# A change to a kernel

A Trainium2 kernel in Tile for eight cores. Each change is traced through the code before it is run; then its result is given, and at the end why.

## The inputs

From the reference program:

~~~python
kernel_name = 'mk_xattn_ffn_d2_seqx_r4_2d5f15'
~~~

The reference program's inputs, by name, type and shape, before any split over the cores:

~~~text
x: bfloat16 [8, 112, 1024]
ctx_4096: bfloat16 [8, 375, 1024]
mask_BxSxS2_ff0: bfloat16 [8, 112, 375]
L0_xattn_Wq: bfloat16 [1024, 1024]
L0_xattn_bq: bfloat16 [1024]
L0_xattn_Wk: bfloat16 [1024, 1024]
L0_xattn_bk: bfloat16 [1024]
L0_ffn_A: bfloat16 [4, 16, 1024]
L0_ffn_B: bfloat16 [4, 1024, 16]
L0_ffn_Wr: bfloat16 [4, 1024]
L1_xattn_wq: bfloat16 [1024, 4096]
L1_xattn_wk: bfloat16 [1024, 1024]
L1_xattn_wv: bfloat16 [1024, 1024]
L1_xattn_wo: bfloat16 [4096, 1024]
L1_ffn_route_w: bfloat16 [8, 1024]
L1_ffn_A: bfloat16 [8, 16, 1024]
L1_ffn_Bw: bfloat16 [8, 1024, 16]
~~~

## The kernel

This version passes the check below. Lines that stand in the diff are not repeated here, as marked.

~~~python
import ml_dtypes
import numpy as np
import concourse.bass as bass
from concourse import mybir
from concourse.libnrt import PhysicalAddress, get_dma_mask_from_physical, logical_to_physical_core_id
F32 = mybir.dt.float32
BF16 = mybir.dt.bfloat16
ACT = mybir.ActivationFunctionType
ALU = mybir.AluOpType
AX = mybir.AxisListType
T = 112
S = 375
PC = 125
NC = 3
D = 1024
KD = 8
HQ = 32
HKV = 8
DK = 128
EPS = 1e-5
NEG = -3.0e38
def input_shard_spec():
    allc = ("core_a", "core_b", "hbm")
    return {
        "x": (allc, None, None),
        "ctx_4096": (allc, None, None),
        "mask_BxSxS2_ff0": (allc, None, None),
        "L0_xattn_Wq": (None, ("core_a", "core_b")),
        "L0_xattn_Wk": (None, "hbm"),
    }
def _rope_tables():
    inv = 1.0 / 10000.0 ** (np.arange(0, DK, 2, dtype=np.float32) / DK)
    ang = np.arange(S, dtype=np.float32)[None, :] * inv[:, None]
    cos = np.concatenate([np.cos(ang), np.cos(ang)], axis=0)
    sin = np.concatenate([-np.sin(ang), np.sin(ang)], axis=0)
    return cos.astype(ml_dtypes.bfloat16), sin.astype(ml_dtypes.bfloat16)
def kernel(tc, ins, outs):
    nc = tc.nc
    out = outs[0]
    cos_np, sin_np = _rope_tables()
    consts_d = nc.inline_tensor(np.concatenate([np.eye(128).astype(ml_dtypes.bfloat16), cos_np, sin_np], axis=1), name="consts_c")
    import contextlib
    with contextlib.ExitStack() as es:
        const = es.enter_context(tc.sbuf_pool(name="const", bufs=1))
        wpool = es.enter_context(tc.sbuf_pool(name="wpool", bufs=1))
        work = es.enter_context(tc.sbuf_pool(name="work", bufs=1))
        rot_ = es.enter_context(tc.sbuf_pool(name="rot", bufs=2))
        small = es.enter_context(tc.sbuf_pool(name="small", bufs=4))
        es.enter_context(tc.manual_schedule(engines={mybir.EngineType.PE, mybir.EngineType.SP}))
        psum = es.enter_context(tc.psum_pool(name="psum", bufs=1))
        def ps(tag, bufs, shape=None, dtype=F32):
# ... lines 52 to 63 stand in the diff
        wq_in = ins["L1_xattn_wq"][:, :].rearrange("(k p) n -> p k n", p=128)
        wo_in = ins["L1_xattn_wo"][:, :].rearrange("(h p) n -> p h n", p=128)
# ... lines 66 to 74 stand in the diff
        for h in range(2):
# ... lines 76 to 95 stand in the diff
        def rsqrt(a):
            nc.scalar.activation(out=a, in_=a, func=ACT.Ln)
            nc.scalar.activation(out=a, in_=a, func=ACT.Exp, scale=-0.5)
        def ln_stats(src):
            st = small.tile([T, 2, nc.vector.BN_STATS_DIM], F32, name="st", tag="st")
            for h in range(2):
                nc.vector.bn_stats(out=st[:, h, :], in_=src[:, h * 512:(h + 1) * 512])
            mv = small.tile([T, 2], F32, name="mv", tag="mv")
            nc.vector.bn_aggr(out=mv[:], in_=st[:])
            rs = small.tile([T, 1], F32, name="rs", tag="rs")
            nc.vector.tensor_scalar(out=rs[:], in0=mv[:, 1:2], scalar1=EPS, scalar2=None, op0=ALU.add)
            rsqrt(rs[:])
            ln = rot_.tile([T, D], BF16, name="ln", tag="ln")
            for h in range(2):
                nc.vector.tensor_scalar(out=ln[:, h * 512:(h + 1) * 512], in0=src[:, h * 512:(h + 1) * 512],
                                        scalar1=mv[:, 0:1], scalar2=rs[:, 0:1], op0=ALU.subtract, op1=ALU.mult)
            return ln
        def ln_T(ln, tag):
            lt = work.tile([128, KD, T], BF16, name=tag)
            tp = ps("tp", 2, [128, KD, 128], BF16)
            for h in range(2):
                for k in range(h * 4, h * 4 + 4):
                    nc.tensor.transpose(tp[:, k, 0:T], ln[:, k * 128:(k + 1) * 128], ident[0:T, 0:T])
            nc.vector.tensor_copy(out=lt[:], in_=tp[:, :, 0:T])
            return lt
        def rope(dst, src, width, tab, cs, sn, eng):
            rt = rot_.tile([128, 512], BF16, name="rt", tag="rt")
            nc.scalar.copy(out=rt[0:64, 0:width], in_=src[64:128, 0:width])
            nc.scalar.copy(out=rt[64:128, 0:width], in_=src[0:64, 0:width])
            nc.vector.tensor_tensor(out=dst, in0=tab(src[:, 0:width], None), in1=tab(None, cs), op=ALU.mult)
            t2 = rot_.tile([128, 512], BF16, name="t2", tag="t2")
            eng.tensor_tensor(out=tab(t2[:, 0:width], None), in0=tab(rt[:, 0:width], None), in1=tab(None, sn), op=ALU.mult)
            nc.vector.tensor_tensor(out=dst, in0=dst, in1=tab(t2[:, 0:width], None), op=ALU.add)
# ... lines 129 to 157 stand in the diff
                nc.tensor.matmul(pm[kk][:, h * 256:(h + 1) * 256], wq0[:, k, kk * 128:(kk + 1) * 128],
# ... lines 159 to 178 stand in the diff
            inc = cc.remote_dma_broadcast_einops(mall[:], msl[:], remote_sem=recv, repeat="R p f -> S p R f")
# ... lines 180 to 192 stand in the diff
            nc.sync.dma_start(out=t[:], in_=wq_in[:, :, g * 512:(g + 1) * 512])
            wq_t.append(t)
        def load_wo(g):
# ... lines 196 to 214 stand in the diff
        bt0f = bt0[:].rearrange("e p j -> e (p j)")
        b1p = const.tile([128, 8, 128], BF16, name="b1p")
        nc.gpsimd.tensor_copy(out=b1p[:].rearrange("p j (e r) -> p e j r", e=8), in_=b1[:])
        bt1 = const.tile([128, 128, KD], BF16, name="bt1")
        bt1f = bt1[:].rearrange("e p j -> e (p j)")
        def bt0_T():
            tp = ps("tp", 2, [128, KD, 128], BF16)
            for j in range(8):
                nc.tensor.transpose(tp[0:64, j, :], b0p[:, j, :], ident)
            nc.scalar.mul(out=bt0[:].rearrange("e p j -> e j p"), in_=tp[0:64, :, :], mul=4.0)
        at1 = const.tile([128, KD, 137], BF16, name="at1")
        csn = const.tile([T, 136], F32, name="csn")
        def at1_T():
            tp = ps("tp", 2, [128, KD, 128], BF16)
            for k in range(KD):
                nc.tensor.transpose(tp[:, k, :], a1[:, k * 128:(k + 1) * 128], ident)
            nc.scalar.copy(out=at1[:, :, 0:128], in_=tp[:])
        def rw1_T():
            tp = ps("tp", 2, [128, KD, 128], BF16)
            for k in range(KD):
                nc.tensor.transpose(tp[:, k, 0:8], rw1[:, k * 128:(k + 1) * 128], ident[0:8, 0:8])
            nc.scalar.copy(out=at1[:, :, 128:136], in_=tp[:, :, 0:8])
            nc.vector.memset(at1[:, :, 136:137], 1.0 / D)
        def bt1_T():
            tp = ps("tp", 2, [128, KD, 128], BF16)
            for j in range(8):
                nc.tensor.transpose(tp[:, j, :], b1p[:, j, :], ident)
            nc.scalar.copy(out=bt1[:].rearrange("e p j -> e j p"), in_=tp[:])
        def colsum():
            p = ps("s", 2)
# ... lines 245 to 266 stand in the diff
                if part == 1:
                    nc.scalar.copy(out=vv[:, c, h * 512:(h + 1) * 512], in_=p[0:PC, :])
            return go
        for h in range(2):
# ... lines 271 to 280 stand in the diff
        q0T = work.tile([128, KD, T], BF16, name="q0T")
        for h in range(2):
            p = ps("s", 2, [128, 4, T])
            for j in range(4):
                for k in range(KD):
                    col = (k % 2) * 512 + j * 128
                    nc.tensor.matmul(p[:, j, :], mall[:, (k // 2) * 2 + h, col:col + 128], lt0[:, k, :], start=k == 0, stop=k == KD - 1)
            nc.vector.tensor_tensor(out=q0T[:, h * 4:(h + 1) * 4, :], in0=p[:], in1=qb[:, h * 4:(h + 1) * 4].unsqueeze(2).to_broadcast([128, 4, T]), op=ALU.add)
        accs = [ps("acc", 2, [128, 4, T]), ps("acc", 2, [128, 4, T])]
        for k in range(KD):
            nc.tensor.matmul(accs[k // 4][:, k % 4, :], xs[:, k * 128:(k + 1) * 128], ident[0:T, 0:T], start=k % 4 == 0, stop=False)
        p = ps("s", 2)
        for j in range(KD):
            nc.tensor.matmul(p[0:T, 0:S], q0T[:, j, :], ct[:, j, :], start=j == 0, stop=j == KD - 1)
        nm = small.tile([T, 1], F32, name="nm", tag="nm")
        nc.vector.tensor_reduce(out=nm[:], in_=p[0:T, 0:S], axis=AX.X, op=ALU.max, negate=True)
        sc0 = 1.0 / 32.0
        nc.vector.tensor_scalar(out=nm[:], in0=nm[:], scalar1=sc0, scalar2=None, op0=ALU.mult)
        pr = rot_.tile([T, S], BF16, name="pr", tag="pr", bufs=8)
        sm = small.tile([T, 1], F32, name="sm", tag="sm", bufs=8)
        nc.scalar.activation(out=pr[:], in_=p[0:T, 0:S], func=ACT.Exp, bias=nm[:, 0:1], scale=sc0, accum_out=sm[:])
# ... lines 302 to 346 stand in the diff
        nc.scalar.activation(out=ge[:], in_=lg[:, 0:4], func=ACT.Exp, bias=ntop[:, 0:1], scale=rs[:, 0:1])
        gs = work.tile([T, 1], F32, name="gs")
        gate = work.tile([T, 4], F32, name="gate")
        nc.vector.scalar_tensor_tensor(out=gate[:], in0=lg[:, 0:4], scalar=top[:, 1:2], in1=ge[:],
                                       op0=ALU.is_ge, op1=ALU.mult, accum_out=gs[:])
        nc.vector.reciprocal(out=gs[:], in_=gs[:])
        nc.vector.tensor_scalar(out=gate[:], in0=gate[:], scalar1=gs[:, 0:1], scalar2=rs[:, 0:1], op0=ALU.mult, op1=ALU.mult)
# ... lines 354 to 360 stand in the diff
        nc.vector.tensor_copy(out=gmT[:], in_=tp[0:64, 0, 0:T])
        for k in range(KD):
            nc.tensor.matmul(accs[k // 4][:, k % 4, :], bt0f[:, k * 128:(k + 1) * 128], gmT[:], start=False, stop=k % 4 == 3, skip_group_check=True)
        xT, sq = evac_sq("b")
# ... lines 365 to 379 stand in the diff
        nc.vector.scalar_tensor_tensor(out=rsb[:], in0=p2[:, 0:T], scalar=EPS, in1=m2[:], op0=ALU.add, op1=ALU.subtract)
        rsqrt(rsb[:])
        cosq = work.tile([128, T], BF16, name="cosq")
        nc.vector.tensor_tensor(out=cosq[:], in0=cos[:, 0:T], in1=rsb[:], op=ALU.mult)
        sinq = work.tile([128, T], BF16, name="sinq")
        nc.vector.tensor_tensor(out=sinq[:], in0=sin[:, 0:T], in1=rsb[:], op=ALU.mult)
        filler(2)
        msk = const.tile([T, S], F32, name="msk")
        nc.gpsimd.tensor_scalar(out=msk[:], in0=mask[:], scalar1=float(np.sqrt(DK)), scalar2=None, op0=ALU.mult)
        isq = float(1.0 / np.sqrt(DK))
        def tab(a, t):
            if t is None:
                return a.rearrange("p (h t) -> p h t", h=4)
            return t[:, 0:T].unsqueeze(1).to_broadcast([128, 4, T])
        qT, oT = {}, {}
        def q_parts(g):
            box = []
            def part(i):
                def go():
                    if i == 0:
# ... lines 400 to 406 stand in the diff
                        rope(qT[g][:], p, 4 * T, tab, cosq, sinq, nc.gpsimd if g else nc.vector)
                return go
            return [part(i) for i in range(4)]
        def wo_mm(g, i, k, last=False):
            nc.tensor.matmul(accs[k // 4][:, k % 4, :], wo_t[g][:, i, k * 128:(k + 1) * 128], oT[g][:, i * T:(i + 1) * T],
                             start=False, stop=last, skip_group_check=True)
        def wo_parts(g):
# ... lines 414 to 419 stand in the diff
            nc.tensor.matmul(s[0:T, 0:S], qT[g][:, i, :], kT[g][:], start=True, stop=True)
            nmx = small.tile([T, 1], F32, name="nmx", tag="nmx", bufs=8)
            nc.vector.tensor_tensor_reduce(out=s[0:T, 0:S], in0=s[0:T, 0:S], in1=msk[:], scale=-isq, scalar=3.0e38,
                                           op0=ALU.add, op1=ALU.min, accum_out=nmx[:])
            pr = rot_.tile([T, S], BF16, name="pr", tag="pr", bufs=8)
            sm = small.tile([T, 1], F32, name="sm", tag="sm", bufs=8)
            nc.scalar.activation(out=pr[:], in_=s[0:T, 0:S], func=ACT.Exp, bias=nmx[:, 0:1], scale=-1.0, accum_out=sm[:])
            rc = small.tile([T, 1], F32, name="rc", tag="rc", bufs=8)
            nc.vector.reciprocal(out=rc[:], in_=sm[:])
            nc.vector.tensor_scalar(out=pr[:], in0=pr[:], scalar1=rc[:, 0:1], scalar2=None, op0=ALU.mult)
            prs[g, i] = pr
        def t_chunk(g, c):
            if c == 0:
                pT[g] = rot_.tile([PC, NC, 4 * T], BF16, name="pT", tag="pT")
            tp = ps("tp", 2, [128, 1024], BF16)
            for i in range(4):
                nc.tensor.transpose(tp[0:PC, i * T:(i + 1) * T], prs[g, i][:, c * PC:(c + 1) * PC], ident[0:T, 0:T])
            if c == 1:
                nc.vector.tensor_copy(out=pT[g][:, c, :], in_=tp[0:PC, 0:4 * T])
            else:
                nc.scalar.copy(out=pT[g][:, c, :], in_=tp[0:PC, 0:4 * T])
        def av(g):
            o = ps("proj", 2)
            for c in range(NC):
                nc.tensor.matmul(o[:, 0:4 * T], vv[:, c, g * 128:(g + 1) * 128], pT[g][:, c, :], start=c == 0, stop=c == NC - 1)
            oT[g] = rot_.tile([128, 4 * T], BF16, name="oT", tag="oT", bufs=3)
            nc.scalar.copy(out=oT[g][:], in_=o[:, 0:4 * T])
        wo_queue = [f for g in range(HKV - 1) for f in wo_parts(g)]
        def wo(n):
            for _ in range(n):
                wo_queue.pop(0)()
        plan = {2: (0, 1, 1, 1), 3: (0, 1, 1, 1), 4: (0, 1, 1, 1), 5: (0, 1, 1, 1), 6: (1, 2, 2, 1), 7: (1, 2, 1, 1)}
        for g in range(HKV):
# ... lines 453 to 473 stand in the diff
        wo(1)
        t_chunk(g, 2)
        wo(1)
        av(g)
        wo(len(wo_queue))
        for b in range(2):
            for i in range(4):
                for k in range(b * 4, b * 4 + 4):
                    wo_mm(g, i, k, last=i == 3 and k % 4 == 3)
# ... lines 483 to 493 stand in the diff
        top1 = work.tile([T, 1], F32, name="top1")
        nc.vector.tensor_reduce(out=top1[:], in_=mu[:, 128:136], axis=AX.X, op=ALU.max)
        nv = work.tile([T, 1], F32, name="nv")
        m2c = work.tile([T, 1], F32, name="m2c")
        nc.scalar.activation(out=m2c[:], in_=st2, func=ACT.Square)
        nc.vector.scalar_tensor_tensor(out=nv[:], in0=p2[0:T, 0:1], scalar=EPS, in1=m2c[:], op0=ALU.add, op1=ALU.subtract)
        nc.vector.reciprocal(out=nv[:], in_=nv[:])
        gate1 = work.tile([T, 8], F32, name="gate1")
        nc.vector.scalar_tensor_tensor(out=gate1[:], in0=mu[:, 128:136], scalar=top1[:, 0:1], in1=mu[:, 128:136], op0=ALU.is_ge, op1=ALU.mult)
        gm1 = work.tile([T, 8, 16], BF16, name="gm1")
        nc.vector.scalar_tensor_tensor(out=gm1[:], in0=mu[:, 0:128].rearrange("t (e r) -> t e r", r=16), scalar=nv[:, 0:1],
# ... lines 505 to 511 stand in the diff
        nc.vector.tensor_copy(out=gmT1[:], in_=tp[:, 0, 0:T])
        with tc.collective(replica_groups=[list(range(8))], shared_outs=[e[:] for e in every], sems=4) as cc:
            for h in range(2):
                nc.tensor.matmul(y[h][0:T, :], gmT1[:], bt1f[:, h * 512:(h + 1) * 512], start=False, stop=True)
                for q in range(2):
                    if h:
                        nc.vector.tensor_copy(out=mine[2 * h + q][:], in_=y[h][0:T, q * 256:(q + 1) * 256])
                    else:
                        nc.scalar.copy(out=mine[2 * h + q][:], in_=y[h][0:T, q * 256:(q + 1) * 256])
            for arm in tc.SwitchCoreId([mybir.EngineType.Pool, mybir.EngineType.SP], n=256):
                rank = arm.logical % 8
                root = logical_to_physical_core_id(arm.logical - rank, arm.node_id_4, trn_type="TRN2")
                pa = PhysicalAddress.from_phys(root)
                masks = [get_dma_mask_from_physical(logical_to_physical_core_id(arm.logical - rank + r, arm.node_id_4, trn_type="TRN2"), root)
                         for r in range(8)]
                if rank == 0:
                    cc.wait_entry_barrier(synchronizes=[e[:] for e in every])
                    for h in range(4):
                        cc.wait_inc(cc.sems[h], sum(bin(m).count("1") for m in masks[1:]), acquire=[every[h][:]])
                    for h in range(4):
                        nc.sync.dma_start(out=out[0, :, h * 256:(h + 1) * 256], in_=mine[h][:])
                        nc.sync.dma_start(out=out[1:8, :, h * 256:(h + 1) * 256].rearrange("b t d -> t b d"), in_=every[h][:])
                else:
                    for h in range(4):
                        cc.remote_dma(every[h][:, rank - 1, :], mine[h][:], remote_sem=cc.sems[h],
                                      pid=pa.pnc, routing_id=pa.rid, dma_engine_mask=masks[rank])
~~~

## The check

Each version is built for the chip and then run in the instruction-level simulator with its race detector on. The run must end, and the outputs must be finite and agree with the reference within bounds. A version can fail by a data race, a semaphore race, a deadlock, NaN or inf, wrong values, a read of memory that it has not written, or a refusal by the build. The simulator fills memory that was never written with NaN and refuses most reads of bytes that still belong to an earlier tile. Tile gives a tile its slot at its first write; tiles of one tag take their slots in the order in which the code first writes them, while other ready work may be reordered; a deadlock over slots is found when the kernel is built.

## Change 1, to the kernel above

~~~diff
--- before.py
+++ after.py
@@ -52,12 +52,9 @@
             return psum.tile(shape or [128, 512], dtype, name=tag, tag=tag, bufs=bufs)
         nc.scalar.preload_act_table_set("natural_log_exp_and_others")
         consts = const.tile([128, 128 + 2 * S], BF16, name="consts")
-        nc.scalar.dma_start(out=consts[:], in_=consts_d[:, :])
         ident, cos, sin = consts[:, 0:128], consts[:, 128:128 + S], consts[:, 128 + S:]
         ctx = const.tile([PC, NC, D], BF16, name="ctx")
         cin = ins["ctx_4096"][0].rearrange("(c p) d -> p c d", p=PC)
-        for c in range(NC):
-            nc.sync.dma_start(out=ctx[:, c, :], in_=cin[:, c, :])
         xs = const.tile([T, D], BF16, name="xs")
         wk_in = ins["L1_xattn_wk"][:, :].rearrange("(k p) n -> p k n", p=128)
         wv_in = ins["L1_xattn_wv"][:, :].rearrange("(k p) n -> p k n", p=128)
@@ -66,9 +63,6 @@
         wk0_in = ins["L0_xattn_Wk"][:, :].rearrange("(k p) n -> p k n", p=128)
         def wtile():
             return wpool.tile([128, KD, 512], BF16, name="w", tag="w", bufs=10)
-        wk_t = [wtile(), wtile()]
-        nc.sync.dma_start(out=wk_t[0][:, :, 0:256], in_=wk_in[:, :, 0:256])
-        nc.sync.dma_start(out=xs[:], in_=ins["x"][0])
         wq0 = wpool.tile([128, KD, 256], BF16, name="wq0")
         nc.sync.dma_start(out=wq0[:], in_=ins["L0_xattn_Wq"][:, :].rearrange("(k p) n -> p k n", p=128))
         wk0 = wtile()
@@ -76,20 +70,14 @@
             nc.sync.dma_start(out=wk0[:, :, h * 256:(h + 1) * 256], in_=wk0_in[:, :, h * 256:(h + 1) * 256])
         bqr = const.tile([KD, 128], BF16, name="bqr")
         nc.sync.dma_start(out=bqr[:], in_=ins["L0_xattn_bq"][:].rearrange("(k p) -> k p", p=128))
+        nc.sync.dma_start(out=consts[:], in_=consts_d[:, :])
+        for c in range(NC):
+            nc.sync.dma_start(out=ctx[:, c, :], in_=cin[:, c, :])
+        wk_t = [wtile(), wtile()]
+        nc.sync.dma_start(out=wk_t[0][:, :, 0:256], in_=wk_in[:, :, 0:256])
+        nc.sync.dma_start(out=xs[:], in_=ins["x"][0])
         nc.sync.dma_start(out=wk_t[0][:, :, 256:512], in_=wk_in[:, :, 256:512])
-        nc.sync.dma_start(out=wk_t[1][:], in_=wk_in[:, :, 512:1024])
-        ar0 = const.tile([68, D], BF16, name="ar0")
-        nc.sync.dma_start(out=ar0[0:64, :], in_=ins["L0_ffn_A"][:, :, :].rearrange("e r f -> (e r) f"))
-        nc.sync.dma_start(out=ar0[64:68, :], in_=ins["L0_ffn_Wr"][:, :])
-        b0 = const.tile([128, 4, 8, 16], BF16, name="b0")
-        nc.sync.dma_start(out=b0[:], in_=ins["L0_ffn_B"][:, :, :].rearrange("e (p j) r -> p e j r", p=128))
-        a1 = const.tile([128, D], BF16, name="a1")
-        nc.sync.dma_start(out=a1[:], in_=ins["L1_ffn_A"][:, :, :].rearrange("e r f -> (e r) f"))
-        rw1 = const.tile([8, D], BF16, name="rw1")
-        nc.sync.dma_start(out=rw1[:], in_=ins["L1_ffn_route_w"][:, :])
-        b1 = const.tile([128, 8, 8, 16], BF16, name="b1")
-        nc.sync.dma_start(out=b1[:], in_=ins["L1_ffn_Bw"][:, :, :].rearrange("e (p j) r -> p e j r", p=128))
-        ones = const.tile([128, 128], BF16, name="ones")
+        ones = const.tile([128, 512], BF16, name="ones")
         nc.vector.memset(ones[:], 1.0)
         inv_d = const.tile([128, 128], BF16, name="inv_d")
         nc.vector.memset(inv_d[:], 1.0 / D)
@@ -129,29 +117,10 @@
         def warm(n):
             p = ps("s", 2)
             for _ in range(n):
-                nc.tensor.matmul(p[:, 0:128], ones[:], ones[:], start=True, stop=True)
-        warm(28)
-        ct = const.tile([128, KD, S], BF16, name="ct")
-        for c in range(NC):
-            tp = ps("tp", 2, [128, KD, 128], BF16)
-            for k in range(KD):
-                nc.tensor.transpose(tp[:, k, 0:PC], ctx[:, c, k * 128:(k + 1) * 128], ident[0:PC, 0:PC])
-            if c == 1:
-                nc.vector.tensor_copy(out=ct[:, :, c * PC:(c + 1) * PC], in_=tp[:, :, 0:PC])
-            else:
-                nc.scalar.copy(out=ct[:, :, c * PC:(c + 1) * PC], in_=tp[:, :, 0:PC])
-        ln = ln_stats(xs)
-        warm(16)
-        kT = [const.tile([128, S], BF16, name=f"kT{g}") for g in range(HKV)]
-        def k_proj(g):
-            p = ps("proj", 2)
-            for k in range(KD):
-                nc.tensor.matmul(p[:, 0:S], wk_t[g // 4][:, k, (g % 4) * 128:(g % 4 + 1) * 128], ct[:, k, :], start=k == 0, stop=k == KD - 1)
-            rope(kT[g][:], p, S, lambda a, t: a if t is None else t, cos, sin, nc.vector)
-        k_proj(0)
-        k_proj(1)
+                nc.tensor.matmul(p[:], ones[:, 0:128], ones[:], start=True, stop=True)
         NM = 2 * 512 + 4
         msl = work.tile([128, NM], BF16, name="msl")
+        warm(20)
         pm = [ps("proj", 2), ps("proj", 2)]
         def m_block(h, kk):
             for k in range(KD):
@@ -159,20 +128,19 @@
                                  wk0[:, k, h * 256:(h + 1) * 256], start=k == 0, stop=k == KD - 1)
         m_block(0, 0)
         m_block(0, 1)
-        lt0 = ln_T(ln, "lt0")
+        m_block(1, 0)
+        nc.scalar.copy(out=msl[:, 0:512], in_=pm[0][:])
         tp = ps("tp", 2, [128, KD, 128], BF16)
         nc.tensor.transpose(tp[:, 0, 0:KD], bqr[:], ident[0:KD, 0:KD])
         bq = const.tile([128, KD], BF16, name="bq")
         nc.vector.tensor_copy(out=bq[:], in_=tp[:, 0, 0:KD])
-        m_block(1, 0)
-        nc.scalar.copy(out=msl[:, 0:512], in_=pm[0][:])
+        m_block(1, 1)
+        nc.scalar.copy(out=msl[:, 512:1024], in_=pm[1][:])
         pb = ps("s", 2)
         for j in range(4):
             for k in range(KD):
                 nc.tensor.matmul(pb[:, j:j + 1], wk0[:, k, j * 128:(j + 1) * 128], bq[:, k:k + 1], start=k == 0, stop=k == KD - 1)
         nc.vector.tensor_copy(out=msl[:, 1024:1028], in_=pb[:, 0:4])
-        m_block(1, 1)
-        nc.scalar.copy(out=msl[:, 512:1024], in_=pm[1][:])
         mall = work.tile([128, 8, NM], BF16, name="mall", tag="big")
         with tc.collective(replica_groups=[list(range(8))], shared_outs=[mall[:]], sems=1) as cc:
             (recv,) = cc.sems
@@ -180,13 +148,23 @@
             cc.wait_inc(recv, inc, acquire=[mall[:]])
         every = [work.tile([T, 7, 256], BF16, name=f"every{h}") for h in range(4)]
         mine = [work.tile([T, 256], BF16, name=f"mine{h}") for h in range(4)]
+        ar0 = const.tile([68, D], BF16, name="ar0")
+        nc.vector.tensor_copy(out=ar0[0:1, 0:1], in_=msl[0:1, 1024:1025])
+        nc.sync.dma_start(out=ar0[0:64, :], in_=ins["L0_ffn_A"][:, :, :].rearrange("e r f -> (e r) f"))
+        nc.sync.dma_start(out=ar0[64:68, :], in_=ins["L0_ffn_Wr"][:, :])
+        b0 = const.tile([128, 4, 8, 16], BF16, name="b0")
+        nc.sync.dma_start(out=b0[:], in_=ins["L0_ffn_B"][:, :, :].rearrange("e (p j) r -> p e j r", p=128))
+        for h in range(2):
+            nc.sync.dma_start(out=wk_t[1][:, :, h * 256:(h + 1) * 256], in_=wk_in[:, :, 512 + h * 256:768 + h * 256])
         wv_t = [wtile(), wtile()]
-        nc.vector.tensor_copy(out=wv_t[0][0:1, 0, 0:1], in_=msl[0:1, 1023:1024])
-        nc.sync.dma_start(out=wv_t[0][:, :, 0:256], in_=wv_in[:, :, 0:256])
-        nc.sync.dma_start(out=wv_t[0][:, :, 256:512], in_=wv_in[:, :, 256:512])
+        for h in range(2):
+            nc.sync.dma_start(out=wv_t[0][:, :, h * 256:(h + 1) * 256], in_=wv_in[:, :, h * 256:(h + 1) * 256])
         nc.sync.dma_start(out=wv_t[1][:], in_=wv_in[:, :, 512:1024])
         mask = const.tile([T, S], BF16, name="mask")
         nc.sync.dma_start(out=mask[:], in_=ins["mask_BxSxS2_ff0"][0])
+        a1 = const.tile([128, D], BF16, name="a1")
+        rw1 = const.tile([8, D], BF16, name="rw1")
+        b1 = const.tile([128, 8, 8, 16], BF16, name="b1")
         wq_t, wo_t = [], []
         def load_wq(g):
             t = wtile()
@@ -196,19 +174,48 @@
             t = wtile()[:].rearrange("p (h a) n -> p h (a n)", a=2)
             nc.sync.dma_start(out=t, in_=wo_in[:, g * 4:(g + 1) * 4, :])
             wo_t.append(t)
-        load_wq(0); load_wq(1); load_wq(2)
+        load_wq(0); load_wq(1)
+        nc.sync.dma_start(out=a1[:], in_=ins["L1_ffn_A"][:, :, :].rearrange("e r f -> (e r) f"))
+        nc.sync.dma_start(out=rw1[:], in_=ins["L1_ffn_route_w"][:, :])
+        load_wq(2)
+        nc.sync.dma_start(out=b1[:], in_=ins["L1_ffn_Bw"][:, :, :].rearrange("e (p j) r -> p e j r", p=128))
         for g in range(3, HKV):
             load_wo(g - 3); load_wq(g)
         for g in range(HKV - 3, HKV):
             load_wo(g)
-        for g in range(2, 6):
-            k_proj(g)
+        ct = const.tile([128, KD, S], BF16, name="ct")
+        for c in range(NC):
+            tp = ps("tp", 2, [128, KD, 128], BF16)
+            for k in range(KD):
+                nc.tensor.transpose(tp[:, k, 0:PC], ctx[:, c, k * 128:(k + 1) * 128], ident[0:PC, 0:PC])
+            if c == 1:
+                nc.vector.tensor_copy(out=ct[:, :, c * PC:(c + 1) * PC], in_=tp[:, :, 0:PC])
+            else:
+                nc.scalar.copy(out=ct[:, :, c * PC:(c + 1) * PC], in_=tp[:, :, 0:PC])
+        kT = [const.tile([128, S], BF16, name=f"kT{g}") for g in range(HKV)]
+        def k_proj(g, tag="proj"):
+            p = ps(tag, 2)
+            for k in range(KD):
+                nc.tensor.matmul(p[:, 0:S], wk_t[g // 4][:, k, (g % 4) * 128:(g % 4 + 1) * 128], ct[:, k, :], start=k == 0, stop=k == KD - 1)
+            rope(kT[g][:], p, S, lambda a, t: a if t is None else t, cos, sin, nc.vector if g < 4 else nc.gpsimd)
+        k_proj(0)
+        k_proj(1)
+        lt0 = ln_T(ln_stats(xs), "lt0")
+        k_proj(2)
+        k_proj(3)
         at0 = const.tile([128, KD, 69], BF16, name="at0")
-        tp = ps("tp", 2, [128, KD, 128], BF16)
-        for k in range(KD):
-            nc.tensor.transpose(tp[:, k, 0:68], ar0[:, k * 128:(k + 1) * 128], ident[0:68, 0:68])
-        nc.scalar.copy(out=at0[:, :, 0:68], in_=tp[:, :, 0:68])
-        nc.vector.memset(at0[:, :, 68:69], 1.0 / D)
+        csn0 = const.tile([T, 68], F32, name="csn0")
+        def at0_T():
+            tp = ps("tp", 2, [128, KD, 128], BF16)
+            for k in range(KD):
+                nc.tensor.transpose(tp[:, k, 0:68], ar0[:, k * 128:(k + 1) * 128], ident[0:68, 0:68])
+            nc.scalar.copy(out=at0[:, :, 0:68], in_=tp[:, :, 0:68])
+            nc.vector.memset(at0[:, :, 68:69], 1.0 / D)
+        def colsum0():
+            p = ps("s", 2)
+            for k in range(KD):
+                nc.tensor.matmul(p[0:T, 0:68], ones[:, 0:T], at0[:, k, 0:68], start=k == 0, stop=k == KD - 1)
+            nc.scalar.mul(out=csn0[:], in_=p[0:T, 0:68], mul=-1.0)
         b0p = const.tile([128, 8, 64], BF16, name="b0p")
         nc.gpsimd.tensor_copy(out=b0p[:].rearrange("p j (e r) -> p e j r", e=4), in_=b0[:])
         bt0 = const.tile([64, 128, KD], BF16, name="bt0")
@@ -245,22 +252,12 @@
             for k in range(KD):
                 nc.tensor.matmul(p[0:T, 0:136], ones[:, 0:T], at1[:, k, 0:136], start=k == 0, stop=k == KD - 1)
             nc.scalar.mul(out=csn[:], in_=p[0:T, 0:136], mul=-1.0)
-        at1_T()
-        rw1_T()
-        bt0_T()
-        bt1_T()
-        colsum()
-        csn0 = const.tile([T, 68], F32, name="csn0")
-        p = ps("s", 2)
-        for k in range(KD):
-            nc.tensor.matmul(p[0:T, 0:68], ones[:, 0:T], at0[:, k, 0:68], start=k == 0, stop=k == KD - 1)
-        nc.scalar.mul(out=csn0[:], in_=p[0:T, 0:68], mul=-1.0)
         vv = const.tile([PC, NC, D], BF16, name="vv")
         fill = []
         def v_half(h, c, part, box):
-            def go():
+            def go(tag="proj"):
                 if part == 0:
-                    box.append(ps("proj", 2))
+                    box.append(ps(tag, 2))
                 p = box[0]
                 for k in range(part * 4, part * 4 + 4):
                     nc.tensor.matmul(p[0:PC, :], ct[:, k, c * PC:(c + 1) * PC], wv_t[h][:, k, :], start=k == 0, stop=k == KD - 1)
@@ -271,10 +268,10 @@
             for c in range(NC):
                 box = []
                 fill += [v_half(h, c, 0, box), v_half(h, c, 1, box)]
-        def filler(n):
+        def filler(n, tag="proj"):
             for _ in range(n):
                 if fill:
-                    fill.pop(0)()
+                    fill.pop(0)(tag)
         qb = work.tile([128, KD], F32, name="qb")
         for h in range(2):
             nc.gpsimd.tensor_copy(out=qb[:, h * 4:(h + 1) * 4], in_=mall[:, h, 1024:1028])
@@ -302,45 +299,46 @@
         rc = small.tile([T, 1], F32, name="rc", tag="rc", bufs=8)
         nc.vector.reciprocal(out=rc[:], in_=sm[:])
         nc.vector.tensor_scalar(out=pr[:], in0=pr[:], scalar1=rc[:, 0:1], scalar2=None, op0=ALU.mult)
-        filler(2)
+        at0_T()
+        k_proj(4)
         tp = ps("tp", 2, [128, KD, 128], BF16)
         for c in range(NC):
             nc.tensor.transpose(tp[0:PC, c, 0:T], pr[:, c * PC:(c + 1) * PC], ident[0:T, 0:T])
         prT = work.tile([PC, NC, T], BF16, name="prT")
         nc.vector.tensor_copy(out=prT[:], in_=tp[0:PC, 0:NC, 0:T])
-        filler(1)
+        colsum0()
+        bt0_T()
         for k in range(KD):
             for c in range(NC):
                 nc.tensor.matmul(accs[k // 4][:, k % 4, :], ctx[:, c, k * 128:(k + 1) * 128], prT[:, c, :], start=False, stop=c == NC - 1 and k % 4 == 3)
         def evac_sq(tag):
-            xT = work.tile([128, KD, T], BF16, name="xT" + tag, tag="xT")
-            sq = work.tile([128, KD, T], BF16, name="sq" + tag, tag="sq")
-            for b in range(2):
-                nc.vector.tensor_copy(out=xT[:, b * 4:(b + 1) * 4, :], in_=accs[b][:])
-                nc.scalar.activation(out=sq[:, b * 4:(b + 1) * 4, :], in_=accs[b][:], func=ACT.Square)
+            xT = [work.tile([128, 4, T], BF16, name=f"xT{tag}{b}", tag=f"xT{b}") for b in range(2)]
+            sq = [work.tile([128, 4, T], BF16, name=f"sq{tag}{b}", tag=f"sq{b}") for b in range(2)]
+            nc.vector.tensor_copy(out=xT[0][:], in_=accs[0][:])
+            nc.vector.tensor_tensor(out=sq[0][:], in0=xT[0][:], in1=xT[0][:], op=ALU.mult)
+            nc.scalar.copy(out=xT[1][:], in_=accs[1][:])
+            nc.scalar.activation(out=sq[1][:], in_=accs[1][:], func=ACT.Square)
             return xT, sq
         xT, sq = evac_sq("a")
-        filler(1)
+        k_proj(5)
         p = ps("s", 2)
         p2 = ps("s", 2)
-        for b in range(2):
-            for k in range(b * 4, b * 4 + 4):
-                nc.tensor.matmul(p[0:T, 0:69], xT[:, k, :], at0[:, k, :], start=k == 0, stop=k == KD - 1)
-            for k in range(b * 4, b * 4 + 4):
-                nc.tensor.matmul(p2[0:T, 0:1], sq[:, k, :], inv_d[:, 0:1], start=k == 0, stop=k == KD - 1)
-        mn = work.tile([T, 1], F32, name="mn")
-        nc.vector.tensor_copy(out=mn[:], in_=p[0:T, 68:69])
-        rs = work.tile([T, 1], F32, name="rs0")
-        nc.vector.scalar_tensor_tensor(out=rs[:], in0=mn[:], scalar=mn[:, 0:1], in1=p2[0:T, 0:1], op0=ALU.mult, op1=ALU.subtract)
-        nc.vector.tensor_scalar(out=rs[:], in0=rs[:], scalar1=-1.0, scalar2=EPS, op0=ALU.mult, op1=ALU.add)
-        rsqrt(rs[:])
+        for k in range(KD):
+            nc.tensor.matmul(p[0:T, 0:69], xT[k // 4][:, k % 4, :], at0[:, k, :], start=k == 0, stop=k == KD - 1)
+        for k in range(KD):
+            nc.tensor.matmul(p2[0:T, 0:1], sq[k // 4][:, k % 4, :], inv_d[:, 0:1], start=k == 0, stop=k == KD - 1)
+        mn = p[0:T, 68:69]
         lg = work.tile([T, 8], F32, name="lg")
         nc.vector.memset(lg[:], NEG)
-        nc.vector.scalar_tensor_tensor(out=lg[:, 0:4], in0=csn0[:, 64:68], scalar=mn[:, 0:1], in1=p[0:T, 64:68], op0=ALU.mult, op1=ALU.add)
+        nc.vector.scalar_tensor_tensor(out=lg[:, 0:4], in0=csn0[:, 64:68], scalar=mn, in1=p[0:T, 64:68], op0=ALU.mult, op1=ALU.add)
         top = work.tile([T, 8], F32, name="top")
         nc.vector.max(out=top[:], in_=lg[:])
+        rs = work.tile([T, 1], F32, name="rs0")
+        nc.scalar.activation(out=rs[:], in_=mn, func=ACT.Square)
+        nc.vector.scalar_tensor_tensor(out=rs[:], in0=p2[0:T, 0:1], scalar=EPS, in1=rs[:], op0=ALU.add, op1=ALU.subtract)
+        rsqrt(rs[:])
         mu0 = work.tile([T, 64], F32, name="mu0")
-        nc.vector.scalar_tensor_tensor(out=mu0[:], in0=csn0[:, 0:64], scalar=mn[:, 0:1], in1=p[0:T, 0:64], op0=ALU.mult, op1=ALU.add)
+        nc.vector.scalar_tensor_tensor(out=mu0[:], in0=csn0[:, 0:64], scalar=mn, in1=p[0:T, 0:64], op0=ALU.mult, op1=ALU.add)
         ntop = work.tile([T, 1], F32, name="ntop")
         nc.vector.tensor_scalar(out=ntop[:], in0=top[:, 0:1], scalar1=rs[:, 0:1], scalar2=-1.0, op0=ALU.mult, op1=ALU.mult)
         ge = work.tile([T, 4], F32, name="ge")
@@ -354,7 +352,8 @@
         gm = work.tile([T, 4, 16], BF16, name="gm")
         nc.vector.tensor_tensor(out=gm[:], in0=mu0[:].rearrange("t (e r) -> t e r", r=16),
                                 in1=gate[:].unsqueeze(2).to_broadcast([T, 4, 16]), op=ALU.mult)
-        filler(3)
+        k_proj(6)
+        filler(2)
         tp = ps("tp", 2, [128, KD, 128], BF16)
         nc.tensor.transpose(tp[0:64, 0, 0:T], gm[:].rearrange("t e r -> t (e r)"), ident[0:T, 0:T])
         gmT = work.tile([64, T], BF16, name="gmT")
@@ -365,15 +364,15 @@
         filler(1)
         p = ps("s", 2)
         for k in range(KD):
-            nc.tensor.matmul(p[:, 0:T], inv_d[:], xT[:, k, :], start=k == 0, stop=k == KD - 1)
+            nc.tensor.matmul(p[:, 0:T], inv_d[:], xT[k // 4][:, k % 4, :], start=k == 0, stop=k == KD - 1)
         mnb = work.tile([128, T], F32, name="mnb")
         nc.scalar.copy(out=mnb[:], in_=p[:, 0:T])
         p2 = ps("s", 2)
         for k in range(KD):
-            nc.tensor.matmul(p2[:, 0:T], inv_d[:], sq[:, k, :], start=k == 0, stop=k == KD - 1)
-        lt2 = work.tile([128, KD, T], BF16, name="lt2")
+            nc.tensor.matmul(p2[:, 0:T], inv_d[:], sq[k // 4][:, k % 4, :], start=k == 0, stop=k == KD - 1)
+        lt2 = [work.tile([128, 4, T], BF16, name=f"lt2{b}") for b in range(2)]
         for b in range(2):
-            nc.vector.tensor_tensor(out=lt2[:, b * 4:(b + 1) * 4, :], in0=accs[b][:], in1=mnb[:].unsqueeze(1).to_broadcast([128, 4, T]), op=ALU.subtract)
+            nc.vector.tensor_tensor(out=lt2[b][:], in0=accs[b][:], in1=mnb[:].unsqueeze(1).to_broadcast([128, 4, T]), op=ALU.subtract)
         m2 = work.tile([128, T], F32, name="m2")
         nc.scalar.activation(out=m2[:], in_=mnb[:], func=ACT.Square)
         rsb = work.tile([128, T], F32, name="rsb")
@@ -400,7 +399,7 @@
                         box.append(ps("proj", 2))
                     p = box[0]
                     for k in range(KD):
-                        nc.tensor.matmul(p[:, i * T:(i + 1) * T], wq_t[g][:, k, i * 128:(i + 1) * 128], lt2[:, k, :],
+                        nc.tensor.matmul(p[:, i * T:(i + 1) * T], wq_t[g][:, k, i * 128:(i + 1) * 128], lt2[k // 4][:, k % 4, :],
                                          start=k == 0, stop=k == KD - 1)
                     if i == 3:
                         qT[g] = rot_.tile([128, 4, T], BF16, name="qT", tag="qT", bufs=3)
@@ -414,6 +413,7 @@
             return [lambda i=i: [wo_mm(g, i, k) for k in range(KD)] for i in range(4)]
         for f in q_parts(0) + q_parts(1):
             f()
+        filler(1)
         prs, pT, box_o = {}, {}, {}
         def s_head(g, i):
             s = ps("s", 2)
@@ -453,21 +453,29 @@
             qp = q_parts(g + 2) if g + 2 < HKV else []
             for i in range(4):
                 s_head(g, i)
-                if g:
-                    if i == 1:
-                        t_chunk(g - 1, 0); t_chunk(g - 1, 1)
-                    elif i == 2:
-                        t_chunk(g - 1, 2)
-                    elif i == 3:
-                        av(g - 1)
+                if g and i == 3:
+                    av(g - 1)
                 if qp:
                     qp[i]()
-                if g == 0 and i < 2:
-                    k_proj(6 + i)
-                elif g < 2:
-                    filler(1)
+                if g == 0:
+                    if i == 0:
+                        filler(1)
+                        k_proj(7, "tp")
+                    else:
+                        filler(1, "tp")
+                elif g == 1:
+                    if i == 0:
+                        filler(2)
+                    if i == 2:
+                        at1_T(); rw1_T()
+                    if i == 3:
+                        bt1_T(); colsum()
                 else:
                     wo(plan[g][i])
+                if g and i == 1:
+                    t_chunk(g - 1, 0); t_chunk(g - 1, 1)
+                if g and i == 2:
+                    t_chunk(g - 1, 2)
         g = HKV - 1
         wo(3)
         t_chunk(g, 0); t_chunk(g, 1)
@@ -483,11 +491,10 @@
         x3T, sq = evac_sq("c")
         p = ps("s", 2)
         p2 = ps("s", 2)
-        for b in range(2):
-            for k in range(b * 4, b * 4 + 4):
-                nc.tensor.matmul(p[0:T, 0:137], x3T[:, k, :], at1[:, k, :], start=k == 0, stop=k == KD - 1)
-            for k in range(b * 4, b * 4 + 4):
-                nc.tensor.matmul(p2[0:T, 0:1], sq[:, k, :], inv_d[:, 0:1], start=k == 0, stop=k == KD - 1)
+        for k in range(KD):
+            nc.tensor.matmul(p[0:T, 0:137], x3T[k // 4][:, k % 4, :], at1[:, k, :], start=k == 0, stop=k == KD - 1)
+        for k in range(KD):
+            nc.tensor.matmul(p2[0:T, 0:1], sq[k // 4][:, k % 4, :], inv_d[:, 0:1], start=k == 0, stop=k == KD - 1)
         st2 = p[0:T, 136:137]
         mu = work.tile([T, 136], F32, name="mu")
         nc.vector.scalar_tensor_tensor(out=mu[:], in0=csn[:], scalar=st2, in1=p[0:T, 0:136], op0=ALU.mult, op1=ALU.add)
@@ -505,7 +512,7 @@
                                        in1=gate1[:].unsqueeze(2).to_broadcast([T, 8, 16]), op0=ALU.mult, op1=ALU.mult)
         y = [ps("proj", 2), ps("proj", 2)]
         for k in range(KD):
-            nc.tensor.matmul(y[k // 4][0:T, (k % 4) * 128:(k % 4 + 1) * 128], x3T[:, k, :], ident, start=k % 4 == 0, stop=False)
+            nc.tensor.matmul(y[k // 4][0:T, (k % 4) * 128:(k % 4 + 1) * 128], x3T[k // 4][:, k % 4, :], ident, start=k % 4 == 0, stop=False)
         tp = ps("tp", 2, [128, KD, 128], BF16)
         nc.tensor.transpose(tp[:, 0, 0:T], gm1[:].rearrange("t e r -> t (e r)"), ident[0:T, 0:T])
         gmT1 = work.tile([128, T], BF16, name="gmT1")
~~~

### Trace

1. Hunks in order.
   - Hunks 1–3: `consts`, `ctx`, `wk_t[0]` and `xs` loads move behind `wq0`, `wk0`, `bqr`, all on SP. `ar0`, `b0`, `a1`, `rw1`, `b1` loads leave. `ones` grows from 128 to 512 columns.
   - Hunks 4–5: warm matmuls become N=512. `ct`, `k_proj(0..1)` and `ln_T` move later. `pm` and `msl` are reordered.
   - Hunk 6: `ar0` gets a DVE gate write from `msl`. `wk_t[1]` and `wv_t[0]` load in halves.
   - Hunks 7–9: `a1`, `rw1`, `b1` load among the weights. `k_proj` gains a tag and GpSimd from g=4. `at0_T`, `colsum0` and `filler(n, tag)` appear.
   - Hunks 10–12: `xT`, `sq`, `lt2` become lists of halves. `mn` becomes a PSUM view. Variance is recast.
   - Hunks 13–16: q matmuls, the head loop and the tail follow the lists. `k_proj(7, "tp")` and `filler(1, "tp")` use the `tp` tag.

2. SP order. PE and SP are under `manual_schedule`. `ar0[0:1, 0:1]` is written from `msl[0:1, 1024:1025]`, then the DMA overwrites it. Could SP wait on something it must load later? `msl[:,1024:1028]` needs `pb`, which needs `wk0`, `bq`, `bqr` and `ident`. All four loads precede `ar0`. No cycle.

3. Slots of `w`, 10 of them. First writes: wk0, wk0-half pair, wk_t[0], wk_t[1], wv0, wv1, wq0, wq1, wq2, wo0, wq3 count as ten tiles (the two `wk0` halves are one tile). The eleventh, wo1, needs `wk0` back, free after `pb`. wq4 is twelfth and needs `wk_t[0]`, free after `k_proj(3)`. wo2 can take the slot of wq0, free after q_parts(0). q_parts(5) at g=3 needs the fourteenth tile, and by then wv0, wv1 and wq1–3 are free too. The last three are wo5–wo7, behind wq4 onward. PE never needs a load behind a slot that only later PE work frees.

4. Fill count. `fill` has 2·3·2 = 12 pieces. Calls: 2, 1, 2, 1, then four in g=0, then 2 at g=1, i=0: 12. `av(0)` at g=1, i=3 therefore finds all of `vv` written.

5. Does an open `proj` tile block q? Pieces 0,1 are h0c0; piece 2 opens h0c1; pieces 3,4 close it and open h0c2. Then q_parts(0) and (1) run before piece 5. With two slots, h0c2 holds one and q0 takes the other. q1 may start once `rope(qT[0])` has read q0. Under strict rotation q1 would need h0c2's slot and hang. The passing loop kept q2 open while `k_proj(6)`, `k_proj(7)` and fillers each took the other slot, which rotation would have deadlocked, so slots come from the free ones. No hang.

6. g=0: q2 is open through i=3, piece 6 takes the other `proj` slot and closes at i=1. `k_proj(7,"tp")` is [128,512] F32, 2 KiB, equal to the [128,8,128] BF16 tile. Piece 7 ignores its tag and uses `box[0]`; piece 8 opens `tp`, piece 9 closes it. At g=1, i=0 pieces 10,11 share `proj` with q3, and are closed before `av(0)`. The banks are 2+2+2+2 = 8.

7. `tp` in g=1: chunks 0,1 at i=1, then chunk 2 after `at1_T`, `rw1_T` at i=2; `av(0)` at i=3 follows. `pr` live at (1,3): chunk 2 of g=0 has already been queued, so at most 7 older plus one. `a1`, `rw1` are loaded before; `colsum` reads `at1` after its three writes.

8. PSUM operands. `lg` takes `csn0` from SBUF, `p` from PSUM and `mn` as a pointer scalar. The Trainium skill's PSUM page permits one tensor input from PSUM on VectorE and does not count pointer scalars. `rs`: ScalarE Square of `mn`, then p2 + EPS − mean². This is the variance plus EPS, so the sign is right. `sq[0]` comes from SBUF `xT[0]`. GpSimd's new `rope` product reads `rt` and `sin` and writes `t2`, all SBUF.

9. Halves: `xT[k // 4][:, k % 4, :]` covers k=0, 3, 4, 7 as [0][0], [0][3], [1][0], [1][3]. `wk_t[1]` halves read columns 512–767 and 768–1023. `ones[:, 0:128]` by `ones[:]` fills exactly one bank. `m_block(1,0)` uses columns 256–511 of `pm[0]` after the first half is finished; `first_mm` clears bits, not data. Values hold.

10. Space. `ones` adds 768 bytes; is there room? Every tile appears in the printed lines, and SBUF tiles pad to 32 bytes per partition.
   - const: consts 1760, ctx 6144, xs 2048, bqr 256, ones 1024, inv_d 256, ar0 2048, b0 1024, mask 768, a1+rw1+b1 6144, ct 6016, kT 6144, at0 1120, csn0 288, b0p 1024, bt0+b1p+bt1 6144, at1 2208, csn 544, vv 6144, bq 32, msk 1504: 52,640.
   - wpool: 81,920 + 4096 = 86,016.
   - work: msl 2080, mall 16,448, every 14,336, mine 2048, lt0, q0T, xT, sq, lt2 8960 together, prT 672, mnb+m2+rsb 1344, cosq+sinq 448, mu 544, mu0+gm1 512, gm 128, gmT+gmT1 448, and twelve 32-byte tiles 384: 48,352.
   - rot: ln 4096, rt+t2 4096, pr 6144, pT 5376, qT+oT 5376: 25,088.
   - small: st 256 (six statistics assumed), mv+rs+nm 384, sm+nmx+rc 768: 1408.
   The total is 213,504 bytes.

11. The Trainium skill's SBUF page gives 224 KiB active less 16 KiB of descriptor scratch, about 208 KiB, or 212,992 bytes. The new total exceeds it by 512. Before the change `ones` was 256 bytes and `mn` took 32, giving 212,768, which fits by 224. Splitting `xT`, `sq` and `lt2` adds nothing, since 896 is a multiple of 32. The finding rests on the 32-byte padding and the rounded limit: without padding the sum would fit.

12. Weighing. Slot order, fill count, PSUM operands, gates and values close. The one item left open is space, where the 512-column `ones` crosses the stated budget by a few hundred bytes. If that budget is exact, pool allocation fails at build, before any instruction runs. The forecast is a build refusal for lack of SBUF, with a real chance of passing if the true limit or padding is slightly kinder.

Verdict before the run: the build refuses it (chance of passing: 48 in 100).

### Result

The version was refused by the build.

~~~text
ValueError: Not enough space for pool "small" with 1.375 kb per partition, max_allocated=0 in MemoryType.SB. There was 0.71875 kb per partition left
Pool allocated at kernel.py:58
~~~

## Trying a fix

Steps 10 and 11 found this fault. Pool "small" needs 1.375 kb, 1408 bytes as summed, and 0.71875 kb, 736 bytes, was left: 672 short. Widening `ones` added 768. The warm-up can borrow an `rt` slot of exactly 1024 bytes, idle until `rope`, and keep N=512.

~~~diff
--- before.py
+++ after.py
@@ -78,5 +78,7 @@
         nc.sync.dma_start(out=xs[:], in_=ins["x"][0])
         nc.sync.dma_start(out=wk_t[0][:, :, 256:512], in_=wk_in[:, :, 256:512])
-        ones = const.tile([128, 512], BF16, name="ones")
+        ones = const.tile([128, 128], BF16, name="ones")
+        wide = rot_.tile([128, 512], BF16, name="wide", tag="rt")
+        nc.vector.memset(wide[:], 1.0)
         nc.vector.memset(ones[:], 1.0)
         inv_d = const.tile([128, 128], BF16, name="inv_d")
@@ -118,5 +120,5 @@
             p = ps("s", 2)
             for _ in range(n):
-                nc.tensor.matmul(p[:], ones[:, 0:128], ones[:], start=True, stop=True)
+                nc.tensor.matmul(p[:], ones[:], wide[:], start=True, stop=True)
         NM = 2 * 512 + 4
         msl = work.tile([128, NM], BF16, name="msl")
~~~

The `const` pool gives back 768 bytes, so 1504 are left for the 1408 of `small`, with 96 spare. `wide` has the shape and type of `rt`, so `rot` does not grow. Its last reads, the 20 warm matmuls, stand before every `rope`, so its slot comes free without a cycle. The remaining risk is a fault in slots or synchronisation that the early refusal hid; the trace found none. Chance of passing: 77 in 100.

The patched version passed the check.

The run confirms that the smaller `ones` and the borrowed `rt` slot fit SBUF and that the patched version passes; it was not run on a chip. The patch cures the fault for the check. It keeps the N=512 warm-up and gives up only the independence of that `rt` slot, whose next user now waits for the 20 warm matmuls. The spare 96 bytes follow from the message by arithmetic; the run does not show them.

## Why change 1 failed

The rule comes from the message: each pool needs its whole size free in SBUF when it is allocated. The Trainium skill's SBUF page gives the ceiling, about 208 KiB usable per partition. Before the change the narrower `ones`, less the `mn` tile that the change drops, made the total 736 bytes smaller. That left 64 bytes beyond what `small` takes, and this margin protected the passing kernel.

On a chip. The build refuses this version, so no program exists and nothing reaches a chip.

The trace in hindsight. The forecast of a refusal for lack of SBUF was right; steps 10 and 11 decided it.

Step 11, "exceeds it by 512": the message gives 672. Step 11, "which fits by 224": the message implies 64. Both come from taking about 208 KiB as exactly 212,992 bytes. With the sums of step 10, the message puts the space at 212,832 bytes, 160 less.

Step 2, "All four loads precede `ar0`": `bq` is a DVE copy from `tp`, so three are loaded.

Step 1, "Hunks 13–16": the diff has a seventeenth hunk, the `y` matmuls reading `x3T[k // 4]`, which step 9's indices cover.

The size that the message gives for `small` agrees with the padding and with the six statistics that step 10 assumed. The refusal could not settle the slot findings of steps 3 to 7. The patched version, which keeps every `bufs` count and adds one user to tag `rt`, passed, so no slot deadlock was hidden behind the refusal.

To carry over. When a change widens or adds a tile in a kernel that nearly fills SBUF, add all pools with 32-byte padding and treat a margin of a few hundred bytes under about 208 KiB as unproven; look also for a rotating slot of the right size that stands idle while the wide tile is needed.
